# A change to a kernel

A Trainium2 kernel in Tile for eight cores. Each change is traced through the code before it is run; then its result is given, and at the end why.

## The inputs

From the reference program:

~~~python
kernel_name = 'mk_seq_preln_d1_jaxref_r4_785af5'
~~~

The reference program's inputs, by name, type and shape, before any split over the cores:

~~~text
L0_attn_x: bfloat16 [32, 512, 256]
L0_attn_Wq: bfloat16 [256, 256]
L0_attn_Wk: bfloat16 [256, 256]
L0_attn_Wv: bfloat16 [256, 256]
L0_attn_Wu: bfloat16 [256, 256]
L0_attn_bu: bfloat16 [256]
L0_ffn_W_r: bfloat16 [256, 256]
L0_ffn_W_k: bfloat16 [256, 256]
L0_ffn_W_v: bfloat16 [256, 256]
L0_ffn_mu_r: bfloat16 [256]
L0_ffn_mu_k: bfloat16 [256]
~~~

## The kernel

This version passes the check below.

~~~python
import numpy as np
from concourse import bass, mybir
BF = mybir.dt.bfloat16
F32 = mybir.dt.float32
ACT = mybir.ActivationFunctionType
ALU = mybir.AluOpType
NB = 4
T = 512
C = 256
NCORES = 8
def input_shard_spec():
    return {"L0_attn_x": (("core_a", "core_b", "hbm"), None, None)}
def _np_bf16(a):
    return a.astype(mybir.dt.np(BF))
def kernel(tc, ins, outs):
    nc = tc.nc
    x_d = ins["L0_attn_x"]
    out_d = outs[0]
    half = 128
    theta = (1.0 / 10000.0 ** (np.arange(half, dtype=np.float32) / np.float32(half))).astype(np.float32)
    ang = theta[:, None] * np.arange(T, dtype=np.float32)[None, :]
    cs_np = np.stack([np.cos(ang), np.sin(ang)], axis=1).astype(np.float32)
    cs_d = nc.inline_tensor(_np_bf16(cs_np.reshape(128, 2 * T)), name="rope_cs")
    id_d = nc.inline_tensor(_np_bf16(np.eye(128, dtype=np.float32)), name="ident")
    ET = mybir.EngineType
    from contextlib import ExitStack
    with ExitStack() as es:
        const = es.enter_context(tc.tile_pool(name="const", bufs=1))
        wk = es.enter_context(tc.tile_pool(name="wk", bufs=2))
        wkp = es.enter_context(tc.tile_pool(name="wkp", bufs=10))
        ps_s = es.enter_context(tc.tile_pool(name="ps_s", bufs=3, space=bass.MemoryType.PSUM))
        ps_av = es.enter_context(tc.tile_pool(name="ps_av", bufs=1, space=bass.MemoryType.PSUM))
        ps_m = es.enter_context(tc.tile_pool(name="ps_m", bufs=1, space=bass.MemoryType.PSUM))
        every = const.tile([128, 2 * NB, NCORES, 2 * C], BF, name="every")
        cc_ = es.enter_context(tc.collective(replica_groups=[list(range(8))], shared_outs=[every[:]], sems=2 * NB))
        es.enter_context(tc.manual_schedule(engines={ET.PE, ET.Activation, ET.DVE, ET.Pool, ET.SP}))
        def mt(shape, dt, name):
            return ps_m.tile(shape, dt, tag="m", name=name)
        def st_(shape, dt, name):
            return ps_s.tile(shape, dt, tag="s", name=name)
        xt = [const.tile([128, 4, C], BF, name=f"x{b}") for b in range(NB)]
        ident = const.tile([128, 128], BF, name="identb")
        cs = const.tile([128, 2, T], BF, name="cs")
        def load_x(b, t0, t1):
            nc.sync.dma_start(out=xt[b][:, t0:t1, :],
                              in_=x_d[b, 128 * t0:128 * t1].rearrange("(a p) c -> p a c", p=128))
        def load_w(name, perm, eng):
            w = const.tile([128, 2, C], BF, name="w_" + name)
            src = ins[name]
            pat = "(p a) c -> p a c" if perm else "(a p) c -> p a c"
            eng.dma_start(out=w[:], in_=src[:, :].rearrange(pat, a=2))
            return w
        load_x(0, 0, 2)
        w_q = load_w("L0_attn_Wq", True, nc.scalar)
        nc.scalar.dma_start(out=ident[:], in_=id_d[:, :])
        w_k = load_w("L0_attn_Wk", True, nc.scalar)
        load_x(0, 2, 4)
        nc.sync.dma_start(out=cs[:].rearrange("p a t -> p (a t)"), in_=cs_d[:, :])
        w_v = load_w("L0_attn_Wv", False, nc.sync)
        mhalf = const.tile([128, 4], F32, name="mhalf")
        nc.gpsimd.memset(mhalf[:], -0.5)
        qk = [const.tile([128, 4, 2, T], BF, name=f"qk{i}") for i in range(2)]
        va = [const.tile([128, 4, 16, 17], BF, name=f"va{i}") for i in range(2)]
        nc.vector.memset(qk[0][:].rearrange("p a b t -> p (a b t)").bitcast(F32), 0.0)
        nc.gpsimd.memset(va[0][:, :, :, 16:17], 1.0)
        late = {}
        def late_loads():
            for b in range(1, NB):
                load_x(b, 0, 4)
            late["w_u"] = load_w("L0_attn_Wu", False, nc.sync)
            late["wf_r"] = load_w("L0_ffn_W_r", False, nc.sync)
            late["wf_k"] = load_w("L0_ffn_W_k", False, nc.sync)
            late["wf_v"] = load_w("L0_ffn_W_v", False, nc.sync)
            mu = const.tile([128, 2, 2], F32, name="mu")
            nc.gpsimd.dma_start(out=mu[:, 0, :], in_=ins["L0_ffn_mu_r"][:].rearrange("(a p) -> p a", p=128))
            nc.gpsimd.dma_start(out=mu[:, 1, :], in_=ins["L0_ffn_mu_k"][:].rearrange("(a p) -> p a", p=128))
            bu = const.tile([128, C], F32, name="bu")
            nc.gpsimd.dma_start(out=bu[:], in_=ins["L0_attn_bu"][:].unsqueeze(0).broadcast_to([128, C]))
            nc.gpsimd.memset(qk[1][:].rearrange("p a b t -> p (a b t)").bitcast(F32), 0.0)
            nc.gpsimd.memset(va[1][:, :, :, 16:17], 1.0)
            late["mu"], late["bu"] = mu, bu
        def transpose_w(w, p):
            for cc in range(2):
                for dd in range(2):
                    nc.tensor.transpose(p[:, cc, dd * 128:(dd + 1) * 128], w[:, dd, cc * 128:(cc + 1) * 128], ident[:])
        def wt_tile(name):
            return const.tile([128, 2, C], BF, name="wt_" + name)
        ffw = {}
        def ffn_u():
            p = mt([128, 2, C], BF, "pw")
            transpose_w(late["w_u"], p)
            ffw["u"] = wt_tile("u")
            nc.vector.tensor_copy(ffw["u"][:], p[:])
        def ffn_plain(key):
            p = mt([128, 2, C], BF, "pw")
            transpose_w(late["wf_" + key], p)
            ffw[key] = wt_tile("f" + key)
            nc.vector.tensor_copy(ffw[key][:], p[:])
        def ffn_v():
            p = mt([128, 2, C], BF, "pw")
            transpose_w(late["wf_v"], p)
            ffw["v"] = wt_tile("v2")
            nc.vector.tensor_scalar_mul(ffw["v"][:], p[:], 0.5)
        def ln_stats(src, n):
            st = wk.tile([128, n, 6], F32, tag=f"st{n}", name="st")
            mv = wk.tile([128, n, 2], F32, tag=f"mv{n}", name="mv")
            rs = wk.tile([128, n], F32, tag=f"rs{n}", name="rs")
            for i in range(n):
                nc.vector.bn_stats(out=st[:, i, :], in_=src[:, i, :])
            for i in range(n):
                nc.vector.bn_aggr(out=mv[:, i, :], in_=st[:, i, :])
            nc.vector.tensor_scalar(out=rs[:], in0=mv[:, :, 1], scalar1=1e-5, scalar2=None, op0=ALU.add)
            nc.gpsimd.tensor_tensor(out=rs[:], in0=rs[:], in1=mhalf[:, :n], op=ALU.pow)
            return mv, rs
        def ln_apply(src, n, out, mv, rs):
            for i in range(n):
                nc.vector.tensor_scalar(out=out[:, i, :], in0=src[:, i, :], scalar1=mv[:, i, 0:1],
                                        scalar2=rs[:, i:i + 1], op0=ALU.subtract, op1=ALU.mult)
        state = {}
        xnT = [None] * NB
        xb = [None] * NB
        def pre_stats(b):
            state["mv"] = ln_stats(xt[b], 4)
        def pre_apply(b):
            xn = wk.tile([128, 4, C], BF, tag="xn", name="xn")
            state["xn"] = xn
            ln_apply(xt[b], 4, xn, *state["mv"])
        def pre_xb(b, t0):
            if t0 == 0:
                xb[b] = wk.tile([128, 4, C], F32, tag="xb", name="xb")
            for t in range(t0, t0 + 2):
                nc.gpsimd.tensor_tensor(out=xb[b][:, t, :], in0=xt[b][:, t, :], in1=late["bu"][:], op=ALU.add)
        def pre_xnT(b):
            xn = state["xn"]
            p = mt([128, 2, T], BF, "pxt")
            for cc in range(2):
                for t in range(4):
                    nc.tensor.transpose(p[:, cc, t * 128:(t + 1) * 128], xn[:, t, cc * 128:(cc + 1) * 128], ident[:])
            xnT[b] = wk.tile([128, 2, T], BF, tag="xnT", name="xnT")
            nc.vector.tensor_copy(xnT[b][:], p[:])
        def proj(b, w_i, e, p, t0, t1):
            wt = (wt_q, wt_k)[w_i]
            wtv = wt[:].rearrange("p a (e d) -> p a e d", e=2)
            for cc in range(2):
                nc.tensor.matmul(p, lhsT=wtv[:, cc, e, :], rhs=xnT[b][:, cc, t0:t1], start=(cc == 0), stop=(cc == 1))
        def pre_proj(b, w_i, e):
            if e == 0:
                state[("tt", w_i)] = wk.tile([128, 4, T], BF, tag="ropet", name="ropet")
            p = mt([128, T], F32, "pqk")
            proj(b, w_i, e, p[:], 0, T)
            eo = wk.tile([128, T], BF, tag="eo", name="eo")
            nc.vector.tensor_copy(eo[:], p[:])
            nc.vector.tensor_tensor(out=state[("tt", w_i)][:, 2 * e:2 * e + 2, :],
                                    in0=eo[:].unsqueeze(1).broadcast_to([128, 2, T]), in1=cs[:], op=ALU.mult)
        def rope(b, w0, w1, eng_re, eng_im, tt, t0, t1, tag, q2=None):
            n = t1 - t0
            pool = wk if tag == "f" else const
            re = pool.tile([128, w1 - w0, n], BF, tag="re" + tag, name="re")
            im = pool.tile([128, w1 - w0, n], BF, tag="im" + tag, name="im")
            eng_re.tensor_tensor(out=re[:], in0=tt[:, :, 0, :], in1=tt[:, :, 3, :], op=ALU.subtract)
            eng_im.tensor_tensor(out=im[:], in0=tt[:, :, 1, :], in1=tt[:, :, 2, :], op=ALU.add)
            for g in range(4):
                for r, (t_, q_) in enumerate(((re, nc.sync), (im, q2 or nc.sync))):
                    q_.dma_start(out=qk[b % 2][r:128:4, g, w0:w1, t0:t1], in_=t_[32 * g:32 * g + 32, :, :])
        def pre_v(b, tp, p=None, eng=None):
            if p is None:
                p = mt([128, 2, C], F32, "pv")
            for t in range(2):
                tok = (2 * tp + t) * 128
                for cc in range(2):
                    nc.tensor.matmul(p[:, t, :], lhsT=xnT[b][:, cc, tok:tok + 128], rhs=wt_v[:, cc, :],
                                     start=(cc == 0), stop=(cc == 1))
            if eng is None:
                nc.vector.tensor_copy(va[b % 2][:, 2 * tp:2 * tp + 2, :, 0:16],
                                      p[:].rearrange("p t (h d) -> p t h d", d=16))
            else:
                nc.scalar.copy(va[b % 2][:, 2 * tp:2 * tp + 2, :, 0:16],
                               p[:].rearrange("p t (h d) -> p t h d", d=16))
        x2T = [None] * NB
        def post_at(u):
            at = state[("attn", u)]
            p = mt([128, 2, 256], BF, "pat")
            for cc in range(2):
                for t in range(2):
                    nc.tensor.transpose(p[:, cc, t * 128:(t + 1) * 128], at[:, t, cc * 128:(cc + 1) * 128], ident[:])
            atT = wk.tile([128, 2, 256], BF, tag="atT", name="atT")
            nc.vector.tensor_copy(atT[:], p[:])
            state[("atT", u)] = atT
        def post_wu(u):
            b, qh = divmod(u, 2)
            atT = state[("atT", u)]
            p2 = mt([128, 2, C], F32, "pwu")
            for t in range(2):
                for cc in range(2):
                    nc.tensor.matmul(p2[:, t, :], lhsT=atT[:, cc, t * 128:(t + 1) * 128], rhs=ffw["u"][:, cc, :],
                                     start=(cc == 0), stop=(cc == 1))
            x1 = wk.tile([128, 2, C], F32, tag="x1", name="x1")
            nc.vector.tensor_tensor(out=x1[:], in0=p2[:], in1=xb[b][:, 2 * qh:2 * qh + 2, :], op=ALU.add)
            state[("x1", u)] = x1
            state["mv2"] = ln_stats(x1, 2)
        def post_apply(u):
            x2n = wk.tile([128, 2, C], BF, tag="x2n", name="x2n")
            ln_apply(state[("x1", u)], 2, x2n, *state["mv2"])
            state["x2n"] = x2n
        def post_x2T(u):
            b, qh = divmod(u, 2)
            x2n = state["x2n"]
            p = mt([128, 2, 256], BF, "px2")
            for cc in range(2):
                for t in range(2):
                    nc.tensor.transpose(p[:, cc, t * 128:(t + 1) * 128], x2n[:, t, cc * 128:(cc + 1) * 128], ident[:])
            if qh == 0:
                x2T[b] = wk.tile([128, 2, 2 + T], BF, tag="x2T", name="x2T")
                nc.vector.memset(x2T[b][:, :, 0:2], 0.0)
            o = 2 + 256 * qh
            xx = x2T[b]
            nc.vector.tensor_copy(xx[:, :, o:o + 256], p[:])
            dx = wk.tile([128, 2, 256], BF, tag="dx", name="dx")
            state["dx"] = dx
            nc.gpsimd.tensor_tensor(out=dx[:], in0=xx[:, :, o:o + 256], in1=xx[:, :, o - 1:o + 255], op=ALU.subtract)
            xk = wk.tile([128, 2, 256], BF, tag="xk", name="xk")
            xr = wk.tile([128, 2, 256], BF, tag="xr", name="xr")
            state[("xk", u)], state[("xr", u)] = xk, xr
            for cc in range(2):
                nc.gpsimd.tensor_scalar(out=xr[:, cc, :], in0=dx[:, cc, :], scalar1=late["mu"][:, 0, cc:cc + 1],
                                        scalar2=None, op0=ALU.mult)
            nc.gpsimd.tensor_tensor(out=xr[:], in0=xr[:], in1=xx[:, :, o - 1:o + 255], op=ALU.add)
        def post_xk(u):
            b, qh = divmod(u, 2)
            o = 2 + 256 * qh
            dx, xx, xk = state["dx"], x2T[b], state[("xk", u)]
            for cc in range(2):
                nc.vector.scalar_tensor_tensor(out=xk[:, cc, :], in0=dx[:, cc, :], scalar=late["mu"][:, 1, cc:cc + 1],
                                               in1=xx[:, cc, o - 1:o + 255], op0=ALU.mult, op1=ALU.add)
        def post_k(u):
            xk = state[("xk", u)]
            p = mt([128, 2, 256], F32, "pk")
            for f in range(2):
                for cc in range(2):
                    nc.tensor.matmul(p[:, f, :], lhsT=ffw["k"][:, cc, f * 128:(f + 1) * 128],
                                     rhs=xk[:, cc, :], start=(cc == 0), stop=(cc == 1))
            ks = wk.tile([128, 2, 256], BF, tag="ks", name="ks")
            rk = wk.tile([128, 2, 256], BF, tag="rk", name="rk")
            nc.vector.tensor_scalar_max(rk[:], p[:], 0.0)
            nc.vector.tensor_tensor(out=ks[:], in0=rk[:], in1=rk[:], op=ALU.mult)
            state[("ks", u)] = ks
        def post_r(u):
            xr = state[("xr", u)]
            p2 = mt([128, 2, C], F32, "pr")
            for t in range(2):
                for cc in range(2):
                    nc.tensor.matmul(p2[:, t, :], lhsT=xr[:, cc, 128 * t:128 * t + 128], rhs=ffw["r"][:, cc, :],
                                     start=(cc == 0), stop=(cc == 1))
            state["pr"] = p2
        def post_tanh(u):
            th = wk.tile([128, 2, C], F32, tag="th", name="th")
            nc.scalar.activation(th[:], state["pr"][:], ACT.Tanh, scale=0.5)
            state[("th", u)] = th
        def post_v2(u):
            b, qh = divmod(u, 2)
            ks, th, x1 = state[("ks", u)], state[("th", u)], state[("x1", u)]
            p = mt([128, 2, C], F32, "pv2")
            for t in range(2):
                for f in range(2):
                    nc.tensor.matmul(p[:, t, :], lhsT=ks[:, f, t * 128:(t + 1) * 128], rhs=ffw["v"][:, f, :],
                                     start=(f == 0), stop=(f == 1))
            o = wk.tile([128, 2, C], F32, tag="o", name="o")
            nc.vector.scalar_tensor_tensor(out=o[:], in0=th[:], scalar=1.0, in1=p[:], op0=ALU.add, op1=ALU.mult)
            y = wk.tile([128, 2 * C], BF, tag="y", name="y")
            nc.vector.tensor_tensor(out=y[:], in0=o[:].rearrange("p a c -> p (a c)"),
                                    in1=x1[:].rearrange("p a c -> p (a c)"), op=ALU.add)
            cc_.remote_dma_broadcast_einops(every[:, u], y[:], remote_sem=cc_.sems[u], repeat="R p f -> S p R f")
        def store(u):
            b, qh = divmod(u, 2)
            cc_.wait_inc(cc_.sems[u], 16, acquire=[every[:, u]])
            for t in range(2):
                o0 = qh * 256 + t * 128
                nc.sync.dma_start(
                    out=out_d[:, o0:o0 + 128, :].rearrange("(r b) p c -> b p r c", b=NB)[b],
                    in_=every[:, u, :, t * C:(t + 1) * C])
        NSLOT = 8 * 2 * NB
        order = [(g, kp) for g in range(4) for kp in range(2)]
        order0 = [(g, kp) for kp in range(2) for g in range(4)]
        def gk(k):
            return order0[k] if k < 8 else order[k % 8]
        s_tiles = {}
        p_tiles = {}
        def emit_S(k):
            u, i = divmod(k, 8)
            b, qh = divmod(u, 2)
            g, kp = gk(k)
            tl = [st_([128, 2, 2, 256], F32, "s") for _ in range(2)]
            for kl in range(2):
                for j in range(4):
                    kc = 2 * kp + kl
                    nc.tensor.matmul(tl[j // 2][:, j % 2, kl, :],
                                     lhsT=qk[b % 2][32 * j:32 * j + 32, g, 1, kc * 128:(kc + 1) * 128],
                                     rhs=qk[b % 2][32 * j:32 * j + 32, g, 0, qh * 256:(qh + 1) * 256],
                                     start=(kl == 0), stop=(kl == 1), skip_group_check=True)
            s_tiles[k] = tl
        def emit_exp(k, h):
            p = wkp.tile([128, 2, 2, 256], BF, tag="p", name="p")
            nc.scalar.activation(p[:], s_tiles[k][h][:], ACT.Exp, scale=0.25)
            p_tiles[(k, h)] = p
        def emit_AV(k, hh):
            u, i = divmod(k, 8)
            b, qh = divmod(u, 2)
            g, kp = gk(k)
            if (g % 2, kp, hh) == (0, 0, 0):
                state["av"] = ps_av.tile([128, 2, 8, 17], F32, tag="av", name="av")
                if g == 0:
                    state[("attn", u)] = wk.tile([128, 2, C], BF, tag="attn", name="attn")
            av = state["av"]
            p = p_tiles.pop((k, hh))
            for jj in range(2):
                j = 2 * hh + jj
                for kl in range(2):
                    for t in range(2):
                        first = (g % 2, kp, j, kl, t) == (0, 0, 0, 0, 0)
                        last = (g % 2, kp, j, kl, t) == (1, 1, 3, 1, 1)
                        nc.tensor.matmul(av[:, t, 4 * (g % 2) + j, :], lhsT=p[:, jj, kl, t * 128:(t + 1) * 128],
                                         rhs=va[b % 2][:, 2 * kp + kl, 4 * g + j, :], start=first, stop=last,
                                         skip_group_check=True)
            if (g % 2, kp, hh) == (1, 1, 1):
                rc = wk.tile([128, 2, 8, 1], F32, tag="rc", name="rc")
                nc.vector.reciprocal(rc[:], av[:, :, :, 16:17])
                hb = (g // 2) * 128
                nc.vector.tensor_tensor(
                    out=state[("attn", u)][:, :, hb:hb + 128].rearrange("p t (h d) -> p t h d", d=16),
                    in0=av[:, :, :, 0:16], in1=rc[:].broadcast_to([128, 2, 8, 16]), op=ALU.mult)
        av_plan = {k: [(k - 1, 0), (k - 1, 1)] for k in range(1, NSLOT + 1)}
        for k, src in ((3, ()), (4, ()), (5, (4,)), (6, (5,)), (7, (2, 3)), (8, (6, 7))):
            av_plan[k] = [(i, h) for i in src for h in range(2)]
        jobs = {}
        def at(k, pos, fn):
            jobs.setdefault((k, pos), []).append(fn)
        def run(k, pos):
            for f in jobs.get((k, pos), []):
                f()
        for u in range(2 * NB):
            k0 = 8 * (u + 1)
            at(k0 + 1, "a", lambda u=u: post_at(u))
            at(k0 + 2, "a", lambda u=u: post_wu(u))
            at(k0 + 4, "c", lambda u=u: post_apply(u))
            at(k0 + 5, "a", lambda u=u: post_x2T(u))
            at(k0 + 6, "c", lambda u=u: post_xk(u))
            at(k0 + 7, "a", lambda u=u: post_k(u))
            at(k0 + 8, "a", lambda u=u: post_r(u))
            at(k0 + 8, "t", lambda u=u: post_tanh(u))
            at(k0 + 9, "b", lambda u=u: post_v2(u))
            at(k0 + 12, "b", lambda u=u: store(u))
        at(0, "b", late_loads)
        at(4, "a", ffn_u)
        at(5, "a", lambda: ffn_plain("k"))
        at(6, "a", lambda: ffn_plain("r"))
        at(7, "b", ffn_v)
        at(5, "b", lambda: pre_xb(0, 0))
        at(6, "b", lambda: pre_xb(0, 2))
        for b in range(1, NB):
            k0 = 16 * (b - 1)
            d = 3 if b == 1 else 0
            at(k0 + d, "c", lambda b=b: pre_stats(b))
            at(k0 + 1 + d, "c", lambda b=b: pre_apply(b))
            at(k0 + 3 + d, "b", lambda b=b: pre_xnT(b))
            at(k0 + 4 + d, "b", lambda b=b: pre_proj(b, 0, 0))
            at(k0 + 6 + d, "b", lambda b=b: pre_proj(b, 0, 1))
            at(k0 + 6 + d, "b", lambda b=b: rope(b, 0, 1, nc.gpsimd, nc.gpsimd, state[("tt", 0)][:].unsqueeze(1), 0, T, "f"))
            at(k0 + 8 + d, "b", lambda b=b: pre_proj(b, 1, 0))
            at(k0 + 9 + d, "b" if d else "a", lambda b=b: pre_proj(b, 1, 1))
            at(k0 + 9 + d, "b", lambda b=b: rope(b, 1, 2, nc.gpsimd, nc.vector, state[("tt", 1)][:].unsqueeze(1), 0, T, "f"))
            at(k0 + 11, "b", lambda b=b: pre_v(b, 0))
            at(k0 + 14, "a", lambda b=b: pre_v(b, 1))
            at(k0 + 12, "c", lambda b=b: pre_xb(b, 0))
            at(k0 + 14, "c", lambda b=b: pre_xb(b, 2))
        pq = st_([128, 2, C], BF, "pwq")
        transpose_w(w_q, pq)
        wt_q = wt_tile("q")
        nc.scalar.copy(wt_q[:], pq[:])
        pk_ = st_([128, 2, C], BF, "pwk")
        transpose_w(w_k, pk_)
        wt_k = wt_tile("k")
        nc.scalar.copy(wt_k[:], pk_[:])
        wt_v = wt_tile("v")
        xnT[0] = wk.tile([128, 2, T], BF, tag="xnT", name="xnT")
        xn0 = wk.tile([128, 4, C], BF, tag="xn", name="xn")
        mvs = [ln_stats(xt[0][:, 2 * h:2 * h + 2, :], 2) for h in range(2)]
        def half_xnT(h):
            ln_apply(xt[0][:, 2 * h:2 * h + 2, :], 2, xn0[:, 2 * h:2 * h + 2, :], *mvs[h])
            p = mt([128, 2, 256], BF, "pxt")
            for cc in range(2):
                for t in range(2):
                    nc.tensor.transpose(p[:, cc, t * 128:(t + 1) * 128], xn0[:, 2 * h + t, cc * 128:(cc + 1) * 128], ident[:])
            nc.vector.tensor_copy(xnT[0][:, :, 256 * h:256 * h + 256], p[:])
        def half_proj(h, w_i, alloc, tt):
            for e in range(2):
                pp = alloc([128, 256], F32, "pqk")
                proj(0, w_i, e, pp[:], 256 * h, 256 * h + 256)
                nc.vector.tensor_tensor(out=tt[:, 2 * e:2 * e + 2, :], in0=pp[:].unsqueeze(1).broadcast_to([128, 2, 256]),
                                        in1=cs[:, :, 256 * h:256 * h + 256], op=ALU.mult)
        def second_half(w_i):
            tt = const.tile([128, 1, 4, 256], BF, tag="tth1", name="tth1")
            half_proj(1, w_i, mt, tt[:, 0])
            rope(0, w_i, w_i + 1, nc.vector, nc.vector, tt, 256, 512, "h1")
        half_xnT(0)
        tt0 = const.tile([128, 2, 4, 256], BF, name="tth0")
        half_proj(0, 0, st_, tt0[:, 0])
        half_proj(0, 1, st_, tt0[:, 1])
        rope(0, 0, 2, nc.vector, nc.vector, tt0, 0, 256, "h0", q2=nc.scalar)
        pv = mt([128, 2, C], BF, "pwv")
        transpose_w(w_v, pv)
        nc.scalar.copy(wt_v[:], pv[:])
        pre_v(0, 0, eng=nc.scalar)
        emit_S(0)
        emit_exp(0, 0)
        emit_exp(0, 1)
        half_xnT(1)
        at(0, "a", lambda: second_half(1))
        at(1, "a", lambda: second_half(0))
        at(2, "a", lambda: pre_v(0, 1))
        for k in range(NSLOT + 14):
            if k + 1 < NSLOT:
                emit_S(k + 1)
                emit_exp(k + 1, 0)
            run(k, "c")
            run(k, "a")
            for w in av_plan.get(k, ()):
                emit_AV(*w)
            run(k, "b")
            run(k, "t")
            if k + 1 < NSLOT:
                emit_exp(k + 1, 1)
~~~

## The check

Each version is built for the chip and then run in the instruction-level simulator with its race detector on. The run must end, and the outputs must be finite and agree with the reference within bounds. A version can fail by a data race, a semaphore race, a deadlock, NaN or inf, wrong values, a read of memory that it has not written, or a refusal by the build. The simulator fills memory that was never written with NaN and refuses most reads of bytes that still belong to an earlier tile. Tile gives a tile its slot at its first write; tiles of one tag take their slots in the order in which the code first writes them, while other ready work may be reordered; a deadlock over slots is found when the kernel is built.

## Change 1, to the kernel above

~~~diff
--- before.py
+++ after.py
@@ -41,8 +41,8 @@
         xt = [const.tile([128, 4, C], BF, name=f"x{b}") for b in range(NB)]
         ident = const.tile([128, 128], BF, name="identb")
         cs = const.tile([128, 2, T], BF, name="cs")
-        def load_x(b, t0, t1):
-            nc.sync.dma_start(out=xt[b][:, t0:t1, :],
+        def load_x(b, t0, t1, eng):
+            eng.dma_start(out=xt[b][:, t0:t1, :],
                               in_=x_d[b, 128 * t0:128 * t1].rearrange("(a p) c -> p a c", p=128))
         def load_w(name, perm, eng):
             w = const.tile([128, 2, C], BF, name="w_" + name)
@@ -50,35 +50,33 @@
             pat = "(p a) c -> p a c" if perm else "(a p) c -> p a c"
             eng.dma_start(out=w[:], in_=src[:, :].rearrange(pat, a=2))
             return w
-        load_x(0, 0, 2)
+        load_x(0, 0, 2, nc.sync)
         w_q = load_w("L0_attn_Wq", True, nc.scalar)
+        load_x(0, 2, 4, nc.sync)
         nc.scalar.dma_start(out=ident[:], in_=id_d[:, :])
+        nc.sync.dma_start(out=cs[:].rearrange("p a t -> p (a t)"), in_=cs_d[:, :])
         w_k = load_w("L0_attn_Wk", True, nc.scalar)
-        load_x(0, 2, 4)
-        nc.sync.dma_start(out=cs[:].rearrange("p a t -> p (a t)"), in_=cs_d[:, :])
-        w_v = load_w("L0_attn_Wv", False, nc.sync)
+        w_v = load_w("L0_attn_Wv", False, nc.scalar)
+        load_x(1, 0, 4, nc.sync)
+        late = {}
+        for key, name in (("r", "L0_ffn_W_r"), ("u", "L0_attn_Wu"), ("k", "L0_ffn_W_k"), ("v", "L0_ffn_W_v")):
+            late[key] = load_w(name, False, nc.sync)
         mhalf = const.tile([128, 4], F32, name="mhalf")
         nc.gpsimd.memset(mhalf[:], -0.5)
+        mu = const.tile([128, 2, 2], F32, name="mu")
+        bu = const.tile([128, C], F32, name="bu")
         qk = [const.tile([128, 4, 2, T], BF, name=f"qk{i}") for i in range(2)]
         va = [const.tile([128, 4, 16, 17], BF, name=f"va{i}") for i in range(2)]
         nc.vector.memset(qk[0][:].rearrange("p a b t -> p (a b t)").bitcast(F32), 0.0)
         nc.gpsimd.memset(va[0][:, :, :, 16:17], 1.0)
-        late = {}
         def late_loads():
-            for b in range(1, NB):
-                load_x(b, 0, 4)
-            late["w_u"] = load_w("L0_attn_Wu", False, nc.sync)
-            late["wf_r"] = load_w("L0_ffn_W_r", False, nc.sync)
-            late["wf_k"] = load_w("L0_ffn_W_k", False, nc.sync)
-            late["wf_v"] = load_w("L0_ffn_W_v", False, nc.sync)
-            mu = const.tile([128, 2, 2], F32, name="mu")
+            for b in range(2, NB):
+                load_x(b, 0, 4, nc.sync)
             nc.gpsimd.dma_start(out=mu[:, 0, :], in_=ins["L0_ffn_mu_r"][:].rearrange("(a p) -> p a", p=128))
             nc.gpsimd.dma_start(out=mu[:, 1, :], in_=ins["L0_ffn_mu_k"][:].rearrange("(a p) -> p a", p=128))
-            bu = const.tile([128, C], F32, name="bu")
             nc.gpsimd.dma_start(out=bu[:], in_=ins["L0_attn_bu"][:].unsqueeze(0).broadcast_to([128, C]))
             nc.gpsimd.memset(qk[1][:].rearrange("p a b t -> p (a b t)").bitcast(F32), 0.0)
             nc.gpsimd.memset(va[1][:, :, :, 16:17], 1.0)
-            late["mu"], late["bu"] = mu, bu
         def transpose_w(w, p):
             for cc in range(2):
                 for dd in range(2):
@@ -88,17 +86,17 @@
         ffw = {}
         def ffn_u():
             p = mt([128, 2, C], BF, "pw")
-            transpose_w(late["w_u"], p)
+            transpose_w(late["u"], p)
             ffw["u"] = wt_tile("u")
             nc.vector.tensor_copy(ffw["u"][:], p[:])
         def ffn_plain(key):
             p = mt([128, 2, C], BF, "pw")
-            transpose_w(late["wf_" + key], p)
+            transpose_w(late[key], p)
             ffw[key] = wt_tile("f" + key)
             nc.vector.tensor_copy(ffw[key][:], p[:])
         def ffn_v():
             p = mt([128, 2, C], BF, "pw")
-            transpose_w(late["wf_v"], p)
+            transpose_w(late["v"], p)
             ffw["v"] = wt_tile("v2")
             nc.vector.tensor_scalar_mul(ffw["v"][:], p[:], 0.5)
         def ln_stats(src, n):
@@ -129,7 +127,7 @@
             if t0 == 0:
                 xb[b] = wk.tile([128, 4, C], F32, tag="xb", name="xb")
             for t in range(t0, t0 + 2):
-                nc.gpsimd.tensor_tensor(out=xb[b][:, t, :], in0=xt[b][:, t, :], in1=late["bu"][:], op=ALU.add)
+                nc.gpsimd.tensor_tensor(out=xb[b][:, t, :], in0=xt[b][:, t, :], in1=bu[:], op=ALU.add)
         def pre_xnT(b):
             xn = state["xn"]
             p = mt([128, 2, T], BF, "pxt")
@@ -222,7 +220,7 @@
             xr = wk.tile([128, 2, 256], BF, tag="xr", name="xr")
             state[("xk", u)], state[("xr", u)] = xk, xr
             for cc in range(2):
-                nc.gpsimd.tensor_scalar(out=xr[:, cc, :], in0=dx[:, cc, :], scalar1=late["mu"][:, 0, cc:cc + 1],
+                nc.gpsimd.tensor_scalar(out=xr[:, cc, :], in0=dx[:, cc, :], scalar1=mu[:, 0, cc:cc + 1],
                                         scalar2=None, op0=ALU.mult)
             nc.gpsimd.tensor_tensor(out=xr[:], in0=xr[:], in1=xx[:, :, o - 1:o + 255], op=ALU.add)
         def post_xk(u):
@@ -230,7 +228,7 @@
             o = 2 + 256 * qh
             dx, xx, xk = state["dx"], x2T[b], state[("xk", u)]
             for cc in range(2):
-                nc.vector.scalar_tensor_tensor(out=xk[:, cc, :], in0=dx[:, cc, :], scalar=late["mu"][:, 1, cc:cc + 1],
+                nc.vector.scalar_tensor_tensor(out=xk[:, cc, :], in0=dx[:, cc, :], scalar=mu[:, 1, cc:cc + 1],
                                                in1=xx[:, cc, o - 1:o + 255], op0=ALU.mult, op1=ALU.add)
         def post_k(u):
             xk = state[("xk", u)]
@@ -251,10 +249,12 @@
                 for cc in range(2):
                     nc.tensor.matmul(p2[:, t, :], lhsT=xr[:, cc, 128 * t:128 * t + 128], rhs=ffw["r"][:, cc, :],
                                      start=(cc == 0), stop=(cc == 1))
-            state["pr"] = p2
+            zr = wk.tile([128, 2, C], F32, tag="zr", name="zr")
+            nc.vector.tensor_copy(zr[:], p2[:])
+            state["zr"] = zr
         def post_tanh(u):
             th = wk.tile([128, 2, C], F32, tag="th", name="th")
-            nc.scalar.activation(th[:], state["pr"][:], ACT.Tanh, scale=0.5)
+            nc.scalar.activation(th[:], state["zr"][:], ACT.Tanh, scale=0.5)
             state[("th", u)] = th
         def post_v2(u):
             b, qh = divmod(u, 2)
@@ -337,7 +337,7 @@
         def run(k, pos):
             for f in jobs.get((k, pos), []):
                 f()
-        for u in range(2 * NB):
+        for u in range(2 * NB - 1):
             k0 = 8 * (u + 1)
             at(k0 + 1, "a", lambda u=u: post_at(u))
             at(k0 + 2, "a", lambda u=u: post_wu(u))
@@ -346,31 +346,31 @@
             at(k0 + 6, "c", lambda u=u: post_xk(u))
             at(k0 + 7, "a", lambda u=u: post_k(u))
             at(k0 + 8, "a", lambda u=u: post_r(u))
-            at(k0 + 8, "t", lambda u=u: post_tanh(u))
-            at(k0 + 9, "b", lambda u=u: post_v2(u))
-            at(k0 + 12, "b", lambda u=u: store(u))
+            at(k0 + 9, "t", lambda u=u: post_tanh(u))
+            at(k0 + 10, "b", lambda u=u: post_v2(u))
+            at(min(k0 + 13, NSLOT + 1), "b", lambda u=u: store(u))
         at(0, "b", late_loads)
-        at(4, "a", ffn_u)
-        at(5, "a", lambda: ffn_plain("k"))
-        at(6, "a", lambda: ffn_plain("r"))
-        at(7, "b", ffn_v)
-        at(5, "b", lambda: pre_xb(0, 0))
-        at(6, "b", lambda: pre_xb(0, 2))
+        at(2, "b", ffn_v)
+        at(3, "a", lambda: ffn_plain("r"))
+        at(7, "a", ffn_u)
+        at(8, "a", lambda: ffn_plain("k"))
+        at(7, "c", lambda: pre_xb(0, 0))
+        at(8, "c", lambda: pre_xb(0, 2))
         for b in range(1, NB):
             k0 = 16 * (b - 1)
-            d = 3 if b == 1 else 0
+            d = 1 if b == 1 else 0
             at(k0 + d, "c", lambda b=b: pre_stats(b))
             at(k0 + 1 + d, "c", lambda b=b: pre_apply(b))
-            at(k0 + 3 + d, "b", lambda b=b: pre_xnT(b))
-            at(k0 + 4 + d, "b", lambda b=b: pre_proj(b, 0, 0))
-            at(k0 + 6 + d, "b", lambda b=b: pre_proj(b, 0, 1))
-            at(k0 + 6 + d, "b", lambda b=b: rope(b, 0, 1, nc.gpsimd, nc.gpsimd, state[("tt", 0)][:].unsqueeze(1), 0, T, "f"))
-            at(k0 + 8 + d, "b", lambda b=b: pre_proj(b, 1, 0))
-            at(k0 + 9 + d, "b" if d else "a", lambda b=b: pre_proj(b, 1, 1))
-            at(k0 + 9 + d, "b", lambda b=b: rope(b, 1, 2, nc.gpsimd, nc.vector, state[("tt", 1)][:].unsqueeze(1), 0, T, "f"))
-            at(k0 + 11, "b", lambda b=b: pre_v(b, 0))
-            at(k0 + 14, "a", lambda b=b: pre_v(b, 1))
-            at(k0 + 12, "c", lambda b=b: pre_xb(b, 0))
+            at(k0 + 3 + d, "a", lambda b=b: pre_xnT(b))
+            at(k0 + 4 + d, "a", lambda b=b: pre_proj(b, 0, 0))
+            at(k0 + 6, "a", lambda b=b: pre_proj(b, 0, 1))
+            at(k0 + 6, "b", lambda b=b: rope(b, 0, 1, nc.gpsimd, nc.gpsimd, state[("tt", 0)][:].unsqueeze(1), 0, T, "f"))
+            at(k0 + 11, "a", lambda b=b: pre_proj(b, 1, 0))
+            at(k0 + 12, "a", lambda b=b: pre_proj(b, 1, 1))
+            at(k0 + 12, "b", lambda b=b: rope(b, 1, 2, nc.gpsimd, nc.vector, state[("tt", 1)][:].unsqueeze(1), 0, T, "f"))
+            at(k0 + 14, "a", lambda b=b: pre_v(b, 0))
+            at(k0 + 14, "b", lambda b=b: pre_v(b, 1))
+            at(k0 + 10, "c", lambda b=b: pre_xb(b, 0))
             at(k0 + 14, "c", lambda b=b: pre_xb(b, 2))
         pq = st_([128, 2, C], BF, "pwq")
         transpose_w(w_q, pq)
@@ -417,7 +417,7 @@
         at(0, "a", lambda: second_half(1))
         at(1, "a", lambda: second_half(0))
         at(2, "a", lambda: pre_v(0, 1))
-        for k in range(NSLOT + 14):
+        for k in range(NSLOT + 2):
             if k + 1 < NSLOT:
                 emit_S(k + 1)
                 emit_exp(k + 1, 0)
@@ -429,3 +429,72 @@
             run(k, "t")
             if k + 1 < NSLOT:
                 emit_exp(k + 1, 1)
+        u = 2 * NB - 1
+        b, qh = divmod(u, 2)
+        attn = state[("attn", u)]
+        xx = x2T[b]
+        o = 2 + 256 * qh
+        def tt_(shape, dt, name):
+            return wk.tile(shape, dt, tag="tl_" + name, name=name)
+        atT, x1, pa = [None] * 2, [None] * 2, [None] * 2
+        for t in range(2):
+            pa[t] = st_([128, 2, 128], BF, "pat")
+            for cc in range(2):
+                nc.tensor.transpose(pa[t][:, cc, :], attn[:, t, cc * 128:(cc + 1) * 128], ident[:])
+        for t in range(2):
+            atT[t] = tt_([128, 2, 128], BF, "atT")
+            if t == 0:
+                nc.vector.tensor_copy(atT[t][:], pa[t][:])
+            else:
+                nc.scalar.copy(atT[t][:], pa[t][:])
+        pw = [st_([128, C], F32, "pwu") for _ in range(2)]
+        for t in range(2):
+            for cc in range(2):
+                nc.tensor.matmul(pw[t][:], lhsT=atT[t][:, cc, :], rhs=ffw["u"][:, cc, :], start=(cc == 0), stop=(cc == 1))
+        mv, rs, x2n = [None] * 2, [None] * 2, [None] * 2
+        for t in range(2):
+            x1[t] = tt_([128, 1, C], F32, "x1")
+            nc.vector.tensor_tensor(out=x1[t][:, 0], in0=pw[t][:], in1=xb[b][:, 2 * qh + t, :], op=ALU.add)
+            mv[t], rs[t] = ln_stats(x1[t], 1)
+        for t in range(2):
+            x2n[t] = tt_([128, 1, C], BF, "x2n")
+            ln_apply(x1[t], 1, x2n[t], mv[t], rs[t])
+            px = st_([128, 2, 128], BF, "px2")
+            for cc in range(2):
+                nc.tensor.transpose(px[:, cc, :], x2n[t][:, 0, cc * 128:(cc + 1) * 128], ident[:])
+            ot = o + 128 * t
+            nc.vector.tensor_copy(xx[:, :, ot:ot + 128], px[:])
+            dx = tt_([128, 2, 128], BF, "dx")
+            xk, xr = tt_([128, 2, 128], BF, "xk"), tt_([128, 2, 128], BF, "xr")
+            nc.vector.tensor_tensor(out=dx[:], in0=xx[:, :, ot:ot + 128], in1=xx[:, :, ot - 1:ot + 127], op=ALU.subtract)
+            for i, m_ in ((1, xk), (0, xr)):
+                for cc in range(2):
+                    nc.vector.scalar_tensor_tensor(out=m_[:, cc, :], in0=dx[:, cc, :], scalar=mu[:, i, cc:cc + 1],
+                                                   in1=xx[:, cc, ot - 1:ot + 127], op0=ALU.mult, op1=ALU.add)
+            state[("tl", t)] = (xk, xr)
+        pk2, pr2 = [None] * 2, [None] * 2
+        y = wk.tile([128, 2 * C], BF, tag="y", name="y")
+        for t in range(2):
+            xk, xr = state[("tl", t)]
+            pk2 = st_([128, 2, 128], F32, "pk")
+            for f in range(2):
+                for cc in range(2):
+                    nc.tensor.matmul(pk2[:, f, :], lhsT=ffw["k"][:, cc, f * 128:(f + 1) * 128], rhs=xk[:, cc, :],
+                                     start=(cc == 0), stop=(cc == 1))
+            pr2 = st_([128, C], F32, "pr")
+            for cc in range(2):
+                nc.tensor.matmul(pr2[:], lhsT=xr[:, cc, :], rhs=ffw["r"][:, cc, :], start=(cc == 0), stop=(cc == 1))
+            rk = tt_([128, 2, 128], BF, "rk")
+            nc.scalar.activation(rk[:], pk2[:], ACT.Relu)
+            ks = tt_([128, 2, 128], BF, "ks")
+            nc.vector.tensor_tensor(out=ks[:], in0=rk[:], in1=rk[:], op=ALU.mult)
+            th = tt_([128, C], F32, "th")
+            nc.scalar.activation(th[:], pr2[:], ACT.Tanh, scale=0.5)
+            pv2 = mt([128, C], F32, "pv2")
+            for f in range(2):
+                nc.tensor.matmul(pv2[:], lhsT=ks[:, f, :], rhs=ffw["v"][:, f, :], start=(f == 0), stop=(f == 1))
+            oo = tt_([128, C], F32, "o")
+            nc.vector.scalar_tensor_tensor(out=oo[:], in0=th[:], scalar=1.0, in1=pv2[:], op0=ALU.add, op1=ALU.mult)
+            nc.vector.tensor_tensor(out=y[:, t * C:(t + 1) * C], in0=oo[:], in1=x1[t][:, 0], op=ALU.add)
+        cc_.remote_dma_broadcast_einops(every[:, u], y[:], remote_sem=cc_.sems[u], repeat="R p f -> S p R f")
+        store(u)
~~~

### Trace

1. Hunks in order.
 - `load_x` gains `eng`. The opening loads are reordered, with w_v on the Activation queue and x1 plus the four `late` weights on SP at the start. `mu` and `bu`, still tiles in `const`, are now made before `late_loads`.
 - `late_loads` keeps x2, x3, mu, bu and the memsets of qk[1] and va[1].
 - `ffn_*`, `pre_xb`, `post_x2T` and `post_xk` use the new names.
 - `post_r` gains an SBUF tile `zr` in `wk`; `post_tanh` reads it.
 - The job loop covers u = 0..6 with tanh at +9, v2 at +10 and store at `min(k0 + 13, NSLOT + 1)`.
 - The ffn, pre_xb, xnT, proj, rope and pre_v jobs move.
 - The main loop becomes `range(NSLOT + 2)`.
 - A tail for u = 7 adds ten `tl_*` tags in `wk`, three n = 1 statistics tags, PSUM tiles of tags s and m, one broadcast and one store.

2. Names. `late` is filled with keys r, u, k, v before any job runs. `transpose_w(late["u"], p)`, `late[key]` and `late["v"]` find them. `mu` and `bu` are written at (0,"b"). The first bu read is at (7,"c") in `pre_xb(0, 0)`, and the first mu read is in `post_x2T(0)` at (13,"a"). Both come later in program order, so the bytes have a writer.

3. The `late` weights. `ffn_v` runs at (2,"b"), r at (3,"a"), u at (7,"a") and k at (8,"a"). The first uses are post_wu(0) at 10, post_k(0) at 15, post_r(0) at 16 and post_v2(0) at 18. Each dictionary entry exists by then.

4. Is block b ready before its scores?
 - For b = 1: pre_stats at 1, apply at 2, xnT at 4, proj at 5 and 6, q rope at (6,"b"), k projections at 11 and 12, k rope at (12,"b"). emit_S(16) is written in trip 15.
 - va[1] is filled at (14,"a") and (14,"b"), and its first AV, slot 16, is in trip 17.
 - For b = 2, the q rope overwrites qk[0] in trip 22, after emit_S(15) in trip 14. va[0] is rewritten in trip 30, after AV(15) in trip 16.
 - At (6,"a") the projection precedes rope at (6,"b").
 Nothing there reads early.

5. Tag reuse. xb has two slots: xb[2] is first written at (26,"c"), and xb[0]'s last read is post_wu(1) at (18,"a"). x1[u+2] comes at k0+18, after post_v2(u) at k0+10. `zr` lives from +8 to +9. With one m bank, `zr` frees `pr` through a DVE copy in the same job, so the next m tile need not wait for tanh. No slot cycle appears in these.

6. PSUM. Tag s is 128 × 2·2·256 F32, 4 KiB, two banks, three slots, six banks. av and m take one each: eight, unchanged. The tail's s and m tiles are no larger. The tail matmuls each write at most one bank.

7. Does each scheduled job fall inside the loop? NSLOT = 8·2·4 = 64, so `range(NSLOT + 2)` ends at k = 65.
 - u = 0: k0 = 8, v2 at 18, store at 21.
 - u = 3: k0 = 32, v2 at 42, store at 45.
 - u = 5: k0 = 48, v2 at 58, store at 61.
 - u = 6: k0 = 56, post_r at 64, tanh at 65, v2 at 66, store at min(69, 65) = 65.
 `at(k0 + 10, "b", lambda u=u: post_v2(u))` registers u = 6 under key (66,"b"), which `run` never visits. The only line that sends to `cc_.sems[6]` is the broadcast in `post_v2`. `store(6)` still executes `cc_.wait_inc(cc_.sems[u], 16, acquire=[every[:, u]])` on every core. No core sends, so that wait can never be met. If the build completes, the run hangs at this wait.

8. Does the new SBUF fit? Growth is not small, so bytes per partition are added.
 - const: every 8·8·512·2 = 65536; x 4·2048 = 8192; ident 256; cs 2048; seven loaded weights 7168; seven wt 7168; bu 1024, mu and mhalf 32; qk 16384; va 4352; tth0 4096; tth1 2048; re/im h0 2048 and h1 1024. Sum 121376.
 - wkp: 10·2048 = 20480.
 - wk per slot, old tags: xn 2048, xb 4096, xnT 2048, ropet 4096, eo 1024, re and im 2048, atT 1024, x1 2048, x2n 1024, x2T 2056, dx, xk, xr, ks, rk 5120, th 2048, o 2048, y 1024, attn 1024, rc and statistics 280. Sum 33056, two slots 66112.
 - Before the change: 121376 + 20480 + 66112 = 207968.

9. The limit. The Trainium skill's SBUF page gives 224 KiB active per partition, about 208 KiB after the 16 KiB descriptor scratch: 212992. The earlier version fits with 5024 spare, unpadded.
 The change adds zr 2048, statistics 36 and tail tags atT 512, x1 1024, x2n 512, dx 512, xk 512, xr 512, rk 512, ks 512, th 1024, o 1024 = 6656. One slot grows by 8740, two slots by 17480.
 New total 225448, which is 12456 over 212992. `tt_` uses `tag="tl_" + name`, so none of these share the older tags' slots, and `wk` stays open until the end. Under the full 224 KiB, 229376, it would fit, but the pool DMAs on gpsimd need the scratch.

10. Tail operands. `nc.scalar.copy(atT[t][:], pa[t][:])` and Relu read PSUM and write SBUF, which ScalarE may do. `scalar_tensor_tensor` has one PSUM input at most. x2T[3] was made by post_x2T(6) at 61, and column `ot - 1` = 257 was written there. These close.

11. Weighing. Two faults stand. The space sum exceeds the usable SBUF by about 12 KiB on every schedule, and it is met at the build. The missing post_v2(6) leaves store(6) waiting for ever, and it is met only when the program runs, unless the builder checks sends against waits, which no printed line shows. The forecast is a build refusal for lack of space; a hang at sems[6] is the runner-up if the allocator's limit is nearer 224 KiB.

Verdict before the run: the build refuses it (chance of passing: 2 in 100).

### Result

The version was refused by the build.

~~~text
ValueError: Not enough space for pool "wkp" with 20 kb per partition, max_allocated=0 in MemoryType.SB. There was 7.34375 kb per partition left
Pool allocated at kernel.py:42
~~~

## Trying a fix

Steps 8 and 9 found this fault: "wkp" needs 20 kb and 7.34375 kb is left, so 12960 bytes are missing, 504 above the unpadded sum. Sharing slots through `tt_` returns 13312. Step 7's lost `post_v2(6)` is mended too, with its store kept behind it.

~~~diff
--- before.py
+++ after.py
@@ -349,5 +349,5 @@
             at(k0 + 9, "t", lambda u=u: post_tanh(u))
             at(k0 + 10, "b", lambda u=u: post_v2(u))
-            at(min(k0 + 13, NSLOT + 1), "b", lambda u=u: store(u))
+            at(min(k0 + 13, NSLOT + 2), "b", lambda u=u: store(u))
         at(0, "b", late_loads)
         at(2, "b", ffn_v)
@@ -418,5 +418,5 @@
         at(1, "a", lambda: second_half(0))
         at(2, "a", lambda: pre_v(0, 1))
-        for k in range(NSLOT + 2):
+        for k in range(NSLOT + 3):
             if k + 1 < NSLOT:
                 emit_S(k + 1)
@@ -436,5 +436,5 @@
         o = 2 + 256 * qh
         def tt_(shape, dt, name):
-            return wk.tile(shape, dt, tag="tl_" + name, name=name)
+            return wk.tile(shape, dt, tag=name, name=name)
         atT, x1, pa = [None] * 2, [None] * 2, [None] * 2
         for t in range(2):
~~~

The ten tail names all exist as tags in `wk` with slots at least as large, so 20832 bytes remain for the 20480 of "wkp", a spare of 352. Each shared tag gets two tail tiles, after every older use in program order, so no slot cycle should arise. Trip 66 runs `post_v2(6)` and then `store(6)`. The risks are the thin spare and a race or deadlock in the moved jobs that the build refusal hid. Chance of passing: 82 in 100.

The patched version passed the check.

The pass confirms that all pools now fit and that trip 66 completes unit 6 without a hang or a reported race; the patched version was not run on a chip. The patch cures both faults. It gives up the tail's separate slots: those tiles now wait for older users. Seven fewer `wkp` slots would cover the bytes but leave three: by `av_plan` the four `p` tiles of k = 2 and 3 stay live until trip 7, behind the AV of k = 4 in trip 5, so the slots would deadlock. No run tested the loop hunks alone.

## Why change 1 failed

The rule is that every SBUF pool open at once must fit in the usable bytes of a partition. It comes from the allocator, which places the pools at the build. Before the change the tail's work ran as ordinary jobs in slots that `wk` already had.

`wk` has `bufs=2`, so each new tag costs twice: the ten `tl_` tags took 13312 bytes, `zr` 4096 and the n = 1 statistics tags 72, or 192 when padded to 32 bytes.

The second fault has its own rule: every announced count needs a send that really runs. The old `range(NSLOT + 14)` reached trip 77 and so visited every job. The shortened loop ended at 65, before `post_v2(6)` at 66, so nothing sent to `cc_.sems[6]`. No run showed the effect of that alone.

On a chip. The build refuses this version, so no program exists and nothing reaches a chip.

The trace in hindsight. The forecast was right, by the real cause. Steps 8 and 9 decided it, and their sums hold when recounted. Padding to 32 bytes explains 344 of the 504 bytes between their shortage and the message's (32 in `const`, 156 per `wk` slot); the last 160 no printed line explains.

Step 7 is false in "`store(6)` still executes `cc_.wait_inc(cc_.sems[u], 16, acquire=[every[:, u]])` on every core": that call executes nothing by default. The reads of `every[:, 6]` wait for the count, and so does the kernel's end. Its finding that trip 66 is never visited holds, and the patched version adds that trip; the hang itself was not run. The result settles step 11's doubt whether the limit lay nearer 224 KiB.

To carry over. When a tail gets its own tags in a pool that stays open, multiply every new tag's bytes by `bufs` and add the padded total to the other pools. Also compare every moved job's trip number with the shortened loop's last trip.
